# A change to a kernel

A Trainium2 kernel in Tile. Each change is traced through the code before it is run; then its result is given, and at the end why.

## The inputs

From the reference program:

~~~python
kernel_name = 'mk_adaln_ffn_d1_seqx_r2_178a76'
~~~

The reference program's inputs, by name, type and shape:

~~~text
x: float32 [2, 2048, 512]
cond_1024: float32 [2, 512]
L0_cond_weight: float32 [512, 512]
L0_ffn_gate_w: float32 [2, 512]
L0_ffn_w1: float32 [2, 512, 2048]
L0_ffn_b1: float32 [2, 2048]
L0_ffn_w2: float32 [2, 2048, 512]
L0_ffn_b2: float32 [2, 512]
L0_ffn_sw1: float32 [512, 2048]
L0_ffn_sb1: float32 [2048]
L0_ffn_sw2: float32 [2048, 512]
L0_ffn_sb2: float32 [512]
~~~

## The kernel

This version passes the check below. Parts that the changes do not touch are left out, as marked.

~~~python
import math
from contextlib import ExitStack
import concourse.bass as bass
import concourse.tile as tile
from concourse import mybir
from concourse.bass import ts
from concourse._compat import with_exitstack
F32 = mybir.dt.float32
I32 = mybir.dt.int32
AF = mybir.ActivationFunctionType
ALU = mybir.AluOpType
@with_exitstack
def kernel_body(
    ctx: ExitStack,
    tc: tile.TileContext,
    xT: bass.AP,
    x: bass.AP,
    condT: bass.AP,
    cw: bass.AP,
    gate: bass.AP,
    w1: bass.AP,
    w2: bass.AP,
# ... lines 23 to 27 left out
):
    nc = tc.nc
    P = 128
    D, N = xT.shape
    B = condT.shape[2]
    E = gate.shape[0]
    H = sw1.shape[1]
    assert E == 2
    KD = D // P
    K2 = KD // 2
    T = 512
    NT = N // T
    TPB = NT // B
    NB = N // P
    HC = H // P
    H2 = HC // 2
    GC = 4
    NG = H // (GC * P)
    U = 2 * T
    NU = N // U
    NLARGE = NU - 1
    MID = NLARGE * U
    MID2 = MID + T
    SMALL = MID2 + 2 * P
    NSMALL = 3
    L = SMALL + NSMALL * P
    NS = L // P
    SCALE = 1.0 / math.sqrt(D)
    EPS = 1e-8
    TIE = 2.0 ** -25
# ... lines 58 to 60 left out
    const = ctx.enter_context(tc.tile_pool(name="const", bufs=1))
    wpool = ctx.enter_context(tc.tile_pool(name="wpool", bufs=3))
    work = ctx.enter_context(tc.tile_pool(name="work", bufs=1))
    dram = ctx.enter_context(tc.tile_pool(name="dram", bufs=1, space=bass.MemoryType.DRAM))
    psum = ctx.enter_context(tc.tile_pool(name="psum", bufs=4, space=bass.MemoryType.PSUM))
    def bank(tag, name):
        return psum.tile([P, T], F32, tag=tag, name=name)
    def io(name, shape=None):
        return work.tile(shape or [P, D], F32, tag="io", name=name, bufs=4)
    zs_all = work.tile([P, 7, K2, T], F32, tag="zs", name="zs_all")
    B11, T1, T2, T4, B21, B22, B12 = range(7)
    def zslot(i, W=T):
        return zs_all[:, i].rearrange("p k w -> p (k w)")[:, : K2 * W].rearrange("p (k w) -> p k w", k=K2)
    zD = dram.tile([N + P, D], F32, name="zD")
    zTD = [dram.tile([P, KD, U], F32, name=f"zTD{u}") for u in range(NU)]
    accD = dram.tile([N + P, D], F32, name="accD")
    s1S = dram.tile([1, H2, P, 4, K2, P], F32, name="s1S")
    s2S = dram.tile([1, 4, P, H2, D // 2], F32, name="s2S")
    s1E = dram.tile([E, H2, P, 4, K2, P], F32, name="s1E")
    s2E = dram.tile([E, 4, P, H2, D // 2], F32, name="s2E")
    H4 = H2 // 2
    LV = ("A11", "A12", "A22", "S1", "S2", "S3", "S4")
    w2S = dram.tile([1, 7, P, 4, H4, P], F32, name="w2S")
    w2E = dram.tile([E, 7, P, 4, H4, P], F32, name="w2E")
    zeroR = dram.tile([E, D], F32, name="zeroR")
    zeroC = dram.tile([E, P, KD], F32, name="zeroC")
    cond_sb = const.tile([P, KD, B], F32, name="cond_sb")
    nc.sync.dma_start(cond_sb, condT)
    cw_sb = wpool.tile([P, KD, D], F32, tag="w2", name="cw_sb")
    cw_v = cw.rearrange("(k p) o -> p k o", p=P)
    xT_v = xT.rearrange("(k p) n -> p k n", p=P)
    xt = {}
    def load_xT(u):
        xt[u] = work.tile([P, KD, U], F32, tag=f"h{u % 2}", name=f"xt{u}")
        for t in range(2):
            nc.sync.dma_start(xt[u][:, :, ts(t, T)], xT_v[:, :, u * U + t * T : u * U + (t + 1) * T])
    ones = const.tile([P, P], F32, name="ones")
    nc.vector.memset(ones, 1.0)
    xt[0] = work.tile([P, KD, U], F32, tag="h0", name="xt0")
    half = K2 * P
    for k in range(K2):
        nc.sync.dma_start(cw_sb[:, k, :half], cw_v[:, k, :half])
        nc.scalar.dma_start(xt[0][:, k, :T], xT_v[:, k, :T])
    nc.sync.dma_start(cw_sb[:, K2:, :half], cw_v[:, K2:, :half])
    nc.scalar.dma_start(xt[0][:, K2:, :T], xT_v[:, K2:, :T])
    nc.sync.dma_start(cw_sb[:, :, half:], cw_v[:, :, half:])
    nc.scalar.dma_start(xt[0][:, :K2, T:], xT_v[:, :K2, T:U])
    nc.sync.dma_start(xt[0][:, K2:, T:], xT_v[:, K2:, T:U])
    b1_sb = const.tile([P, E + 1, HC], F32, name="b1_sb")
    nc.scalar.dma_start(b1_sb, b1T.rearrange("e p c -> p e c"))
    b2_sb = wpool.tile([P, D], F32, tag="w1", name="b2_sb")
    nc.scalar.dma_start(b2_sb[: E + 1, :], b2)
    load_xT(1)
    gate_sb = wpool.tile([P, E, D], F32, tag="w1", name="gate_sb")
    nc.sync.dma_start(gate_sb, gate.unsqueeze(0).to_broadcast([P, E, D]))
    idle = bank("pa", "idle")
    for _ in range(9):
        nc.tensor.matmul(idle[:, :P], ones, ones, start=True, stop=True)
    ident = const.tile([P, P], F32, name="ident")
    nc.gpsimd.memset(ident, 0.0)
    nc.gpsimd.affine_select(
        out=ident, in_=ident, compare_op=ALU.not_equal, fill=1.0,
        base=0, pattern=[[-1, P]], channel_multiplier=1,
    )
    before = const.tile([P, P], F32, name="before")
    nc.gpsimd.memset(before, 0.0)
    nc.gpsimd.affine_select(
        out=before, in_=before, compare_op=ALU.is_ge, fill=1.0,
        base=0, pattern=[[-1, P]], channel_multiplier=1,
    )
    zero_rows = io("zero_rows")
    nc.vector.memset(zero_rows, 0.0)
    nc.gpsimd.dma_start(zD[N:, :], zero_rows)
    nc.gpsimd.dma_start(accD[N:, :], zero_rows)
    tok_i = const.tile([P, NB], I32, name="tok_i")
    nc.gpsimd.iota(tok_i, pattern=[[P, NB]], base=0, channel_multiplier=1)
    tok_f = const.tile([P, NB], F32, name="tok_f")
    nc.vector.tensor_copy(tok_f, tok_i)
    col_i = const.tile([P, P], I32, name="col_i")
    nc.gpsimd.iota(col_i, pattern=[[1, P]], base=0, channel_multiplier=0)
    col_f = const.tile([P, P], F32, name="col_f")
    nc.vector.tensor_copy(col_f, col_i)
    pad_f = const.tile([P, 1], F32, name="pad_f")
    nc.vector.tensor_scalar(pad_f, tok_f[:, :1], float(N + 1), None, add)
    def sums(o, a11, a12, a21, a22):
        s1, s2, s3, s4 = o
        nc.vector.tensor_add(s1, a21, a22)
        nc.vector.tensor_sub(s2, s1, a11)
        nc.vector.tensor_sub(s3, a11, a21)
        nc.vector.tensor_sub(s4, a12, s2)
    ys = const.tile([P, KD, B], F32, name="ys")
    nc.vector.tensor_scalar_mul(ys, cond_sb, SCALE)
    cws = work.tile([P, B, KD, D], F32, tag="O", name="cws")
    def modulate(b, parts=(slice(0, D),)):
        for part in parts:
            for k in range(KD):
                nc.vector.tensor_scalar_mul(cws[:, b, k, part], cw_sb[:, k, part], ys[:, k, b : b + 1])
    def halves(w):
        return [w[:, j * K2 : (j + 1) * K2, i * K2 * P : (i + 1) * K2 * P] for i in range(2) for j in range(2)]
    def sums0(b, tile):
        sums([tile[:, i] for i in range(4)], *halves(cws[:, b]))
        return tile
    modulate(0, (slice(0, half), slice(half, D)))
    cwS = {0: sums0(0, wpool.tile([P, 4, K2, K2 * P], F32, tag="w2", name="cwS0"))}
    ys2 = const.tile([P, KD, B], F32, name="ys2")
    nc.vector.tensor_mul(ys2, ys, ys)
    cw2 = wpool.tile([P, KD, D], F32, tag="w2", name="cw2")
    dd = const.tile([P, KD, B], F32, name="dd")
    bsum = const.tile([P, KD], F32, name="bsum")
    def modulation_parts():
        for k in range(KD):
            nc.scalar.activation(cw2[:, k, :], cw_sb[:, k, :], AF.Square)
        var = const.tile([P, KD, B], F32, name="var")
        pd = bank("po", "pd")
        for k in range(KD):
            nc.tensor.matmul(pd[:B, :D], ys2[:, k, :], cw2[:, k, :], start=(k == 0), stop=(k == KD - 1))
        vr = work.tile([P, D], F32, tag="zrow", name="vr", bufs=2)
        nc.vector.tensor_scalar_add(vr[:B, :], pd[:B, :D], EPS)
        yield
        pv = bank("po", "pv")
        for o in range(KD):
            nc.tensor.transpose(pv[:, ts(o, B)], vr[:B, ts(o, P)], ident[:B, :B])
        nc.vector.tensor_copy(var.rearrange("p k b -> p (k b)"), pv[:, : KD * B])
        root = const.tile([P, KD, B], F32, name="root")
        nc.scalar.activation(root, var, AF.Sqrt)
        d0 = const.tile([P, KD, B], F32, name="d0")
        nc.vector.reciprocal(d0, root)
        nt = const.tile([P, KD, B], F32, name="nt")
        nc.vector.tensor_mul(nt, d0, d0)
        nc.vector.tensor_mul(nt, nt, var)
        nc.vector.tensor_scalar(nt, nt, -0.5, 1.5, ALU.mult, add)
        nc.vector.tensor_mul(dd, d0, nt)
        yield
        pb = bank("po", "pb")
        for o in range(KD):
            nc.tensor.matmul(
                pb[:, o : o + 1], b2_sb[: E + 1, ts(o, P)], ones[: E + 1, :1], start=True, stop=True
            )
        nc.vector.tensor_copy(bsum, pb[:, :KD])
        yield
    modulation = modulation_parts()
    gdiff = work.tile([P, D], F32, tag="zrow", name="gdiff", bufs=2)
    def job1(e, c):
        r = work.tile([P, KD, 2, P], F32, tag="cr", name="r1", bufs=2)
        for i in range(2):
            nc.gpsimd.dma_start(
                r[:, :, i, :], w1[e][:, ts(c + i * H2, P)].rearrange("(k p) h -> p k h", p=P)
            )
        def make():
            o = work.tile([P, 4, K2, P], F32, tag="zp", name="o1")
            lo, hi = slice(0, K2), slice(K2, KD)
            sums([o[:, i] for i in range(4)], r[:, lo, 0], r[:, hi, 0], r[:, lo, 1], r[:, hi, 1])
            nc.sync.dma_start(s1E[e, c], o)
        return make
    def split_twice(todo):
        def load(src, q, *_):
            r = wpool.tile([P, 4, D], F32, tag="w2", name="jobr")
            nc.gpsimd.dma_start(r, src.rearrange("(j k q p) d -> q p (j k) d", p=P, q=H4, k=2)[q])
            return r
        def group(l0, x, y):
            s2_, s3_, s1_, s4_ = (y[:, l0 : l0 + x(0, 0).shape[1], i] for i in range(4))
            sums((s1_, s2_, s3_, s4_), x(0, 0), x(1, 0), x(0, 1), x(1, 1))
        def keep(dst, q, l0, n, y):
            for i in range(4):
                nc.sync.dma_start(dst[l0 : l0 + n].rearrange("l p m q d -> q m p l d")[q, i], y[:, :, i])
        held = load(*todo[0])
        yield
        a, b = slice(0, D // 2), slice(D // 2, D)
        for i, (src, q, dst, store, then) in enumerate(todo):
            r = held
            S = wpool.tile([P, 4, 2, D // 2], F32, tag="w2", name="jobs")
            sums([S[:, i] for i in range(4)], r[:, 0:2, a], r[:, 2:4, a], r[:, 0:2, b], r[:, 2:4, b])
            for k in range(2):
                nc.sync.dma_start(store.rearrange("s p (k q) d -> q k p s d", q=H4)[q, k], S[:, :, k])
            yield
            for l in (0, 2):
                y = work.tile([P, 2, 4, P], F32, tag="cs", name="y", bufs=2)
                group(0, lambda k, m: S[:, l : l + 2, k, ts(m, P)], y)
                keep(dst, q, 3 + l, 2, y)
            if i + 1 < len(todo):
                held = load(*todo[i + 1])
            yield
            y = S.rearrange("p s k d -> p (s k d)")[:, : 12 * P].rearrange("p (l m d) -> p l m d", l=3, m=4)
            rj = r.rearrange("p (j k) d -> p j k d", k=2)
            group(0, lambda k, m: rj[:, :, k, ts(m, P)], y)
            group(2, lambda k, m: rj[:, 1:2, k, D // 2 + m * P : D // 2 + (m + 1) * P], y)
            keep(dst, q, 0, 3, y)
            if then:
                yield
                then(q, r)
            yield
    part = {}
    rb1 = const.tile([P, E, HC], F32, name="rb1")
    nc.vector.tensor_scalar_max(rb1, b1_sb[:, :E, :], 0.0)
    zero_late = []
    def zeros_add(e, q, r):
        if q == 0:
            part[e] = work.tile([P, D], F32, tag="zrow", name=f"part{e}", bufs=2)
        for i in range(4):
            s = rb1[:, e, i * H4 + q : i * H4 + q + 1]
            if q == 0 and i == 0:
                nc.vector.tensor_scalar_mul(part[e], r[:, i, :], s)
            else:
                nc.vector.scalar_tensor_tensor(part[e], r[:, i, :], s, part[e], ALU.mult, add)
        if q == H4 - 1:
            zero_late.append(lambda: zeros_end(e))
    def zeros_end(e):
        pc = bank("pa", f"pcr{e}")
        nc.tensor.matmul(pc[:1, :D], ones[:, :1], part[e], start=True, stop=True)
        row = io(f"crow{e}")
        nc.vector.tensor_copy(row[:1, :], pc[:1, :D])
        nc.gpsimd.dma_start(zeroR[1 - e].unsqueeze(0), row[:1, :])
        pc = bank("pa", f"pcc{e}")
        for o in range(KD):
            nc.tensor.matmul(pc[:, o : o + 1], part[e][:, ts(o, P)], ones[:, :1], start=True, stop=True)
        col = const.tile([P, KD], F32, name=f"ccol{e}")
        nc.vector.tensor_copy(col, pc[:, :KD])
        nc.gpsimd.dma_start(zeroC[1 - e], col)
    class Jobs:
        def __init__(self, jobs):
            self.jobs, self.make = jobs, None
        def step(self, more=True):
            make, self.make = self.make, (self.jobs.pop(0)() if self.jobs and more else None)
            if make:
                make()
    expert_jobs = Jobs([lambda e=e, c=c: job1(e, c) for e in range(E) for c in range(H2)])
    split_jobs = [(sw2, q, w2S[0], s2S[0], None) for q in range(H4)]
    for e in range(E):
        split_jobs += [
            (w2[e], q, w2E[e], s2E[e], lambda q, r, e=e: zeros_add(e, q, r)) for q in range(H4)
        ]
    def split_hooks(n):
        steps = split_twice([split_jobs.pop(0) for _ in range(n)])
        def step():
            for f in zero_late[:]:
                zero_late.remove(f)
                f()
            next(steps, None)
        hooks = {c: [step] for c in range(H2 - 1)}
        hooks.update({("in", c): [step] for c in range(H2 - 1)})
        return hooks
    score = const.tile([P, NB], F32, name="score")
    mask = const.tile([P, NB], F32, name="mask")
    zt = {}
    def rows_of(u, j, tag="pa"):
        pt = bank(tag, f"pt{u}_{j}")
        for k in range(KD):
            nc.tensor.transpose(pt[:, ts(k, P)], zt[u][:, k, ts(j, P)], ident)
        zr = io(f"zr{u}_{j}")
        nc.scalar.copy(zr, pt)
        junk = work.tile([P, D], F32, tag="zp", name=f"junk{u}_{j}")
        c = u * (U // P) + j
        nc.vector.scalar_tensor_tensor(
            junk, zr, 1.0, gdiff, ALU.mult, ALU.mult, accum_out=score[:, c : c + 1],
        )
        nc.gpsimd.dma_start(zD[ts(c, P), :], zr)
    def z_sums(W=T):
        z = [zslot(i, W) for i in range(7)]
        nc.vector.tensor_sub(z[T1], z[B12], z[B11])
        nc.vector.tensor_sub(z[T2], z[B22], z[T1])
        nc.vector.tensor_sub(z[B12], z[B22], z[B12])
        nc.vector.tensor_sub(z[T4], z[B21], z[T2])
    def load_z(u):
        for slot, k, t in ((B11, 0, 0), (B21, K2, 0), (B22, K2, T), (B12, 0, T)):
            nc.gpsimd.dma_start(zslot(slot), zTD[u][:, k : k + K2, t : t + T])
    lo, hi, t0, t1 = slice(0, K2), slice(K2, KD), slice(0, T), slice(T, U)
    def z_unit(u):
        b = u * U // (N // B)
        x_ = xt[u]
        z_ = zt[u] = work.tile([P, KD, U], F32, tag=f"h{2 + u % 2}", name=f"zt{u}")
        rows = list(range(U // P)) if u > 0 else []
        a11, a12, a21, a22 = halves(cws[:, b])
        s1, s2, s3, s4 = (cwS[b][:, i] for i in range(4))
        x11, x12, x21, x22 = x_[:, lo, t0], x_[:, lo, t1], x_[:, hi, t0], x_[:, hi, t1]
        x1, x2, x4 = (
            work.tile([P, K2, T], F32, tag=tag, name=f"x{i}_{u}", bufs=2)
            for i, tag in ((1, "cr"), (2, "cr"), (4, "cs"))
        )
        def product(tag, j, a, x, ps=None):
            start = ps is None
            if rows:
                rows_of(u - 1, rows.pop(0), "po" if j in (6, 7, 4, 3) else "pa")
            if start:
                ps = [bank(tag, f"z{j}_{u}_{i}") for i in range(K2)]
            for k in range(K2):
                for i in range(K2):
                    nc.tensor.matmul(
                        ps[i], a[:, k, ts(i, P)], x[:, k, :],
                        start=(start and k == 0), stop=(k == K2 - 1), skip_group_check=not start,
                    )
            return ps
        def temps(tag):
            return [work.tile([P, T], F32, tag=tag, name=f"z{tag}{u}_{i}", bufs=2) for i in range(K2)]
        def scaled(o, i, k):
            nc.scalar.mul(o, i, dd[:, k, b : b + 1])
        c1, u2, u3 = temps("s1"), temps("u2"), temps("u3")
        p1 = product("po", 1, a11, x11)
        for i in range(K2):
            nc.scalar.copy(c1[i], p1[i])
        nc.vector.tensor_sub(x1, x12, x11)
        nc.vector.tensor_sub(x2, x22, x1)
        nc.vector.tensor_sub(x12, x22, x12)
        nc.vector.tensor_sub(x4, x21, x2)
        product("po", 2, a12, x21, p1)
        if u == 0:
            next(modulation)
        p6 = product("pa", 6, s2, x2)
        for i in range(K2):
            nc.vector.tensor_add(u2[i], p6[i], c1[i])
        if u == 0:
            next(modulation)
        for i in range(K2):
            scaled(z_[:, i, t0], p1[i], i)
        p7 = product("pa", 7, s3, x12)
        for i in range(K2):
            nc.vector.tensor_add(u3[i], p7[i], u2[i])
        if u == 0:
            next(modulation)
        if u == NU - 1:
            z_sums()
            first[0][1]()
        p5 = product("po", 5, s1, x1)
        for i in range(K2):
            nc.vector.tensor_add(z_[:, K2 + i, t1], p5[i], u3[i])
            scaled(z_[:, K2 + i, t1], z_[:, K2 + i, t1], K2 + i)
        if u == 0:
            modulate(1)
        if u == NU - 1:
            first[1][1]()
        if u == 1:
            cwS[1] = sums0(1, wpool.tile([P, 4, K2, K2 * P], F32, tag="w2", name="cwS1"))
        p4 = product("pa", 4, a22, x4)
        for i in range(K2):
            nc.vector.tensor_add(z_[:, K2 + i, t0], p4[i], u3[i])
            scaled(z_[:, K2 + i, t0], z_[:, K2 + i, t0], K2 + i)
        nc.gpsimd.dma_start(zTD[u][:, :, t0], z_[:, :, t0])
        product("po", 3, s4, x22, p5)
        for i in range(K2):
            nc.vector.tensor_add(z_[:, i, t1], p5[i], u2[i])
            scaled(z_[:, i, t1], z_[:, i, t1], i)
        nc.gpsimd.dma_start(zTD[u][:, :, t1], z_[:, :, t1])
        for j in rows:
            rows_of(u - 1, j)
    def shared_a1(c):
        return sw1[:, ts(c, P)].rearrange("(k p) h -> p k h", p=P)
    def made(c):
        w = wpool.tile([P, 14, P], F32, tag="w1", name=f"w1m_{c}")
        a21 = work.tile([P, K2, P], F32, tag="hs", name=f"a21_{c}", bufs=2)
        nc.sync.dma_start(w[:, 0:4, :], shared_a1(c))
        nc.sync.dma_start(w[:, 4:6, :], shared_a1(c + H2)[:, K2:, :])
        nc.sync.dma_start(a21, shared_a1(c + H2)[:, :K2, :])
        def make():
            sums([w[:, 6 + 2 * i : 8 + 2 * i] for i in range(4)], w[:, 0:2], w[:, 2:4], a21, w[:, 4:6])
            nc.gpsimd.dma_start(s1S[0, c].rearrange("p s k h -> p (s k) h"), w[:, 6:14])
        return w, make
    first = []
    for u in range(NU):
        if u == NU - 1:
            first += [made(c) for c in range(2)]
        z_unit(u)
        if u + 2 < NU:
            load_xT(u + 2)
        if u == 0:
            nc.vector.tensor_sub(gdiff, gate_sb[:, 1, :], gate_sb[:, 0, :])
        if u == 1:
            load_z(0)
    def small(name, shape=None, dtype=F32):
        return const.tile(shape or [P, 1], dtype, name=name)
    def sort_parts():
        nc.vector.tensor_scalar(mask, score, TIE, None, ALU.is_gt)
        yield
        pr = bank("pa", "pr")
        nc.tensor.matmul(pr[:, :NB], before, mask, start=True, stop=True)
        r1 = small("r1", [P, NB])
        nc.vector.tensor_copy(r1, pr[:, :NB])
        pc = bank("pa", "pc")
        nc.tensor.matmul(pc[:, :NB], ones, mask, start=True, stop=True)
        tot = small("tot", [P, NB])
        nc.vector.tensor_copy(tot, pc[:, :NB])
        yield
        run = tot
        s = 1
        while s < NB:
            nxt = small(f"run{s}", [P, NB])
            nc.vector.tensor_copy(nxt[:, :s], run[:, :s])
            nc.vector.tensor_add(nxt[:, s:], run[:, s:], run[:, : NB - s])
# ... lines 447 to 471 left out
        NPC = NLARGE + 2 + NSMALL
# ... lines 473 to 481 left out
        def step(acc, r, at, by, name):
            jump = small(name, [P, NB])
            nc.vector.tensor_scalar(jump, r, at, by, ALU.is_ge, ALU.mult)
            nc.vector.tensor_add(acc, acc, jump)
        def line(name, of, by, plus):
            v = small(name)
            nc.vector.tensor_scalar(v, of, by, plus, ALU.mult, add)
            return v
# ... lines 490 to 494 left out
        by = line("by0", ua, -1.0, float(MID + T))
        nc.vector.tensor_sub(by, by, tb)
        step(pos0, r0, ua, by, "j0")
        at = small("at1")
# ... lines 499 to 503 left out
        at = line("at2", ua, -1.0, float(MID))
# ... lines 505 to 525 left out
        yield
        pi = bank("po", "pi")
        G = 4
        for c0 in range(0, NB + G, G):
# ... lines 530 to 535 left out
            if c0 < NB:
                at_lo = io(f"at_lo{c0}", [P, G, P])
                at_hi = io(f"at_hi{c0}", [P, G, NS])
                for i in range(G):
                    c = c0 + i
# ... lines 541 to 556 left out
    def begin_late(n):
        for i in range(min(n, len(late))):
            if not isinstance(late[i], list):
                late[i] = [late[i]()]
    def run_late(n, ahead=2):
        begin_late(n)
        for _ in range(min(n, len(late))):
            late.pop(0)[0]()
        begin_late(ahead)
    def unit(name, W, src, bias, row, hooks, after):
        V = 2 * W
        def half_bank(tag, name):
            return bank(tag, name)[:, :W]
        weights, a2, d2, ws, split = src
        h11, h22, h21, h12 = (
            work.tile([P, H2, W], F32, tag=f"h{i}", name=f"h{i}{name}") for i in range(4)
        )
        Q = W // 2
        def quarter(x):
            return x.rearrange("p k w -> p (k w)").rearrange("p (c q) -> p c q", q=Q)
        places = [quarter(zslot(i, W)) for i in range(7)]
        class Operand:
            def __init__(self, x, at):
                left, right = slice(0, Q), slice(Q, W)
                b11, b12, b21, b22 = x[:, :H4, left], x[:, :H4, right], x[:, H4:, left], x[:, H4:, right]
                t1, t2, t4 = (places[i] for i in at[:3])
                t3 = places[at[3]] if len(at) > 3 else b12
                self.of = {"a11": b11, "S1": t1, "S2": t2, "S3": t3, "a22": t4, "a12": b21, "S4": b22}
                self.sums = [
                    lambda: nc.vector.tensor_sub(t1, b12, b11),
                    lambda: nc.vector.tensor_sub(t2, b22, t1),
                    lambda: nc.vector.tensor_sub(t3, b22, b12),
                    lambda: nc.vector.tensor_sub(t4, b21, t2),
                ]
        if split is not None:
            x1 = Operand(h11, (0, 1, 2, 3))
        last = None
        ws = list(ws) + [weights(c) for c in range(len(ws), 2)]
        for c in range(H2):
# ... lines 596 to 602 left out
            def product(ps, wi, zi, start, stop, w=w):
                for k in range(K2):
                    nc.tensor.matmul(
                        ps, w[:, wi + k, :], zslot(zi, W)[:, k, :],
                        start=(start and k == 0), stop=(stop and k == K2 - 1),
                        skip_group_check=not start,
                    )
            def temp(tag):
                return work.tile([P, W], F32, tag=tag, name=f"{tag}{name}_{c}", bufs=2)
            def relu(o, i, half, c=c):
                hc = c + half * H2
                nc.scalar.activation(o, i, AF.Relu, bias=bias[:, hc : hc + 1], scale=1.0)
            s1, u2, u3 = temp("s1"), temp("u2"), temp("u3")
            p1 = half_bank("pa", f"p1{name}_{c}")
            product(p1, 0, B11, True, True)
            nc.scalar.copy(s1, p1)
            if last is not None:
                last()
            p6 = half_bank("pa", f"p6{name}_{c}")
            product(p6, 8, T2, True, True)
            nc.vector.tensor_add(u2, p6, s1)
            product(p1, 2, B21, False, True)
            relu(h11[:, c, :], p1, 0)
            for f in hooks.get(("in", c), ()):
                f()
            p7 = half_bank("pa", f"p7{name}_{c}")
            product(p7, 10, B12, True, True)
            nc.vector.tensor_add(u3, p7, u2)
            p5 = half_bank("po", f"p5{name}_{c}")
            product(p5, 6, T1, True, True)
            nc.vector.tensor_add(h22[:, c, :], p5, u3)
            relu(h22[:, c, :], h22[:, c, :], 1)
            p4 = half_bank("pa", f"p4{name}_{c}")
            product(p4, 4, T4, True, True)
            nc.vector.tensor_add(h21[:, c, :], p4, u3)
            relu(h21[:, c, :], h21[:, c, :], 1)
            def last(c=c, p5=p5, u2=u2, product=product, relu=relu):
                product(p5, 12, B22, False, True)
                nc.vector.tensor_add(h12[:, c, :], p5, u2)
                relu(h12[:, c, :], h12[:, c, :], 0)
            if c > 0:
# ... lines 644 to 646 left out
        if split is not None:
            for f in x1.sums:
                f()
        last()
        run_late(len(late))
        o_t = work.tile([P, KD, V], F32, tag="O", name=f"o{name}")
        lo, hi, t0, t1 = slice(0, K2), slice(K2, KD), slice(0, W), slice(W, V)
        o11, o12, o21, o22 = o_t[:, lo, t0], o_t[:, lo, t1], o_t[:, hi, t0], o_t[:, hi, t1]
        def at(name):
            for f in hooks.get(name, ()):
                f()
        left, right = slice(0, D // 2), slice(D // 2, D)
        def layer2_once():
            def product(tag, j, wsrc, h, ps=None):
                w = wpool.tile([P, H2, D // 2], F32, tag="w2", name=f"w2{name}_{j}")
                nc.sync.dma_start(w, wsrc)
                start = ps is None
                if start:
                    ps = [half_bank(tag, f"q{j}{name}_{i}") for i in range(K2)]
                for c in range(H2):
                    for i in range(K2):
                        nc.tensor.matmul(
                            ps[i], w[:, c, ts(i, P)], h[:, c, :],
                            start=(start and c == 0), stop=(c == H2 - 1), skip_group_check=not start,
                        )
                return ps
            def block_sums(o, x0, x1):
                for c in range(0, H2, 2):
                    nc.vector.tensor_sub(o[:, c : c + 2, :], x0[:, c : c + 2, :], x1[:, c : c + 2, :])
            def tt(o, ps, v):
                for i in range(K2):
                    nc.vector.tensor_add(o[:, i], ps[i], v[:, i])
            def stt(o, ps, b, v):
                for i in range(K2):
                    nc.vector.scalar_tensor_tensor(o[:, i], ps[i], b[:, i : i + 1], v[:, i], add, add)
            q1 = product("po", 1, a2(0)[:, :, left], h11)
            for i in range(K2):
                nc.scalar.copy(o22[:, i], q1[i])
            at("m0")
            block_sums(h11, h12, h11)
            q3 = product("pa", 3, d2(3), h22)
            for i in range(K2):
                nc.scalar.copy(o12[:, i], q3[i])
            product("po", 2, a2(1)[:, :, left], h21, q1)
            for i in range(K2):
                nc.scalar.activation(o11[:, i], q1[i], AF.Identity, bias=row[:, i : i + 1], scale=1.0)
            block_sums(h12, h22, h12)
            at("m1")
            block_sums(h22, h22, h11)
            q7 = product("pa", 7, d2(2), h12)
            block_sums(h21, h21, h22)
            q6 = product("po", 6, d2(1), h22)
            at("m2")
            tt(o21, q6, o22)
            nc.vector.tensor_add(o12, o12, o21)
            tt(o21, q7, o21)
            q5 = product("po", 5, d2(0), h11)
            at("m3")
            stt(o22, q5, row[:, K2:], o21)
            stt(o12, q5, row[:, :K2], o12)
            q4 = product("pa", 4, a2(1)[:, :, right], h21)
            at("m4")
            stt(o21, q4, row[:, K2:], o21)
        def parts(l):
            if l[0] == "S":
                blocks = d2(int(l[1]) - 1)
            else:
                blocks = a2(int(l[2]) - 1)[:, :, right if l == "A22" else left]
            return blocks, split(LV.index(l))
        def layer2_twice():
            c1, c2 = (work.tile([P, K2, W], F32, tag="cr", name=f"c{i}{name}", bufs=2) for i in range(2))
            places.append(quarter(c1))
            def difference(o, x0, x1):
                return [
                    lambda c=c: nc.vector.tensor_sub(o[:, c : c + 2, :], x0[:, c : c + 2, :], x1[:, c : c + 2, :])
                    for c in range(0, H2, 2)
                ]
            x3, x2 = Operand(h22, (4, 5, 6, 7)), Operand(h21, (0, 1, 2, 3))
            x5, x7 = Operand(h11, (4, 5, 6, 7)), Operand(h12, (1, 2, 3))
            x6, x4 = Operand(h22, (4, 5, 6)), Operand(h21, (1, 2, 3))
            def plus(o, x, b=None):
                if b is None:
                    return [lambda: nc.vector.tensor_add(o, o, x)]
                return [
                    lambda i=i: nc.vector.scalar_tensor_tensor(
                        o[:, i], o[:, i], b[:, i : i + 1], x[:, i], add, add
                    )
                    for i in range(K2)
                ]
            def seven(step, l, x, o, fill):
                blocks, sums_of = parts(l)
                w = {}
                t = wpool.tile([P, 4, H4, P], F32, tag="w2", name=f"w2{name}_{step}_0")
                nc.sync.dma_start(t[:, 0], blocks[:, :H4, :P])
                nc.sync.dma_start(t[:, 1:], sums_of[:, :3])
                w.update({m: t[:, i] for i, m in enumerate(("a11", "S2", "S3", "S1"))})
                t = wpool.tile([P, 3 * H4 * P], F32, tag="w2", name=f"w2{name}_{step}_1")
                both = t[:, : 2 * H4 * P].rearrange("p (c d) -> p c d", d=2 * P)
                nc.sync.dma_start(both, blocks[:, H4:, :])
                w["a12"], w["a22"] = both[:, :, :P], both[:, :, P:]
                w["S4"] = t[:, 2 * H4 * P :].rearrange("p (c d) -> p c d", d=P)
                nc.sync.dma_start(w["S4"], sums_of[:, 3])
                o11, o12, o21, o22 = (o[:, i, j * Q : (j + 1) * Q] for i in range(2) for j in range(2))
                fill, n = list(fill), 0
                def product(m, tag=None, ps=None):
                    start = ps is None
                    if start:
                        ps = bank(tag, f"{m}{name}_{step}")[:, :Q]
                    for c in range(H4):
                        nc.tensor.matmul(
                            ps, w[m][:, c, :], x.of[m][:, c, :],
                            start=(start and c == 0), stop=(c == H4 - 1), skip_group_check=not start,
                        )
                    return ps
                def more():
                    nonlocal n
                    n += 1
                    upto = -(-len(fill) * n // 7)
                    for f in fill[len(done) : upto]:
                        f()
                        done.append(f)
                    at(("n", step, n))
                def temp(tag):
                    return work.tile([P, Q], F32, tag=tag, name=f"{tag}{name}_{step}", bufs=2)
                done = []
                s1, u2, u3 = temp("s1"), temp("u2"), temp("s1")
                p1 = product("a11", "po")
                nc.scalar.copy(s1, p1)
                more()
                p5 = product("S1", "po")
                more()
                p6 = product("S2", "pa")
                nc.vector.tensor_add(u2, p6, s1)
                more()
                p7 = product("S3", "pa")
                nc.vector.tensor_add(u3, p7, u2)
                nc.vector.tensor_add(o22, p5, u3)
                more()
                p4 = product("a22", "pa")
                nc.vector.tensor_add(o21, p4, u3)
                more()
                product("a12", ps=p1)
                nc.scalar.copy(o11, p1)
                more()
                product("S4", ps=p5)
                nc.vector.tensor_add(o12, p5, u2)
                more()
            at("m0")
            rlo, rhi = row[:, :K2], row[:, K2:]
            seven(1, "A11", x1, o21, x3.sums)
            seven(3, "S4", x3, o12, difference(h11, h12, h11) + x2.sums)
            seven(2, "A12", x2, o11, difference(h12, h22, h12) + x5.sums)
            seven(5, "S1", x5, o22, difference(h22, h22, h11) + x7.sums)
            at("m2")
            seven(7, "S3", x7, c1, difference(h21, h21, h22) + x6.sums)
            seven(6, "S2", x6, c2, x4.sums + plus(o12, o22) + plus(o22, c1) + plus(o11, o21, rlo))
            at("m3")
            seven(4, "A22", x4, c2, plus(o21, c2) + plus(o12, o21, rlo)
                  + plus(o22, o21, rhi) + plus(o21, c1))
            at("m4")
            for f in plus(o21, c2, rhi):
                f()
        if split is None:
            layer2_once()
        else:
            layer2_twice()
        def put(j):
            then = after(j)
            def rest():
                pt = bank("pa", f"po{name}_{j}")
                for k in range(KD):
                    nc.tensor.transpose(pt[:, ts(k, P)], o_t[:, k, ts(j, P)], ident)
                then(pt)
            return rest
# ... lines 821 to 823 left out
    def piece(name, zt, n, load, bias, hooks, after):
        po = [bank("po", f"po{name}_{j}") for j in range(n // P)]
        prev = None
        def layer2(wt, h, g, thens=None):
            for j in range(n // P):
                for c in range(GC):
                    nc.tensor.matmul(
                        po[j], h[:, c, ts(j, P)], wt[:, c, :],
                        start=(g == 0 and c == 0), stop=(g == NG - 1 and c == GC - 1),
                    )
                if thens:
                    thens[j](po[j])
        for g in range(NG):
            wa, wb = load(g)
            h = work.tile([P, GC, T], F32, tag=f"h{g % 2}", name=f"h{name}_{g}")
            for c in range(GC):
                ph = bank("pa", f"ph{name}_{g}_{c}")
                for k in range(KD):
                    nc.tensor.matmul(
# ... lines 843 to 857 left out
    def hosted(name, zt, load, bias, after):
        W = 2 * P
        po = []
        ws = [load(0, W)]
        def step(c):
# ... lines 863 to 865 left out
            if c == 0:
                po.append(bank("po", f"po{name}"))
            h = work.tile([P, 2, P], F32, tag="hs", name=f"h{name}_{c}", bufs=2)
            ph = bank("pa", f"ph{name}_{c}")
            for i in range(2):
                for k in range(KD):
# ... lines 872 to 880 left out
            def second():
                for i in range(2):
                    at = KD * W + i * D
                    nc.tensor.matmul(
                        po[0], h[:, i, :], w[:, at : at + D],
                        start=(c == 0 and i == 0), stop=(c == H2 - 1 and i == 1),
                    )
                if c == H2 - 1:
                    after(0)(po[0])
            box[name] = second
        hooks = {("in", c): [lambda c=c: step(c)] for c in range(H2)}
        hooks.update({c: [lambda: box.pop(name)()] for c in range(H2)})
        return hooks
    def shared_after(u):
        def after(j):
            c = u * (U // P) + j
            xr = io(f"xr{c}")
            nc.gpsimd.dma_start(xr, x[ts(c, P), :])
            def then(pt):
                nc.vector.tensor_add(xr, pt, xr)
                nc.gpsimd.dma_start(accD[ts(c, P), :], xr)
            return then
        return after
    def stored(a1, d1, name):
        def weights(c):
            w = wpool.tile([P, 14, P], F32, tag="w1", name=f"w1{name}_{c}")
            nc.sync.dma_start(w[:, 0:4, :], a1(c))
            nc.sync.dma_start(w[:, 4:6, :], a1(c + H2)[:, K2:, :])
            nc.sync.dma_start(w[:, 6:14, :], d1(c))
            return w, lambda: None
        return weights
    def shared_weights(u):
        return made if u == 0 else stored(
            shared_a1, lambda c: s1S[0, c].rearrange("p s k h -> p (s k) h"), f"s{u}"
        )
    def shared_src(u, ws):
        return (
            shared_weights(u),
            lambda i: sw2.rearrange("(i c p) d -> i p c d", p=P, i=2)[i],
            lambda s: s2S[0, s],
            ws,
            lambda l: w2S[0, l],
        )
    pieces = [(k * U, U) for k in range(NLARGE)] + [(MID, T), (MID2, 2 * P)]
    pieces += [(SMALL + j * P, P) for j in range(NSMALL)]
    def begin(k):
# ... lines 927 to 930 left out
        b1p = work.tile([P, HC], F32, tag="b1p", name=f"b1p{k}", bufs=3)
        nc.sync.dma_start(b1p, b1T[bass.ds(ev, 1), :, :].rearrange("e p c -> p (e c)"))
        if pieces[k][1] >= T:
            zero = work.tile([P, KD], F32, tag="zc", name=f"zc{k}", bufs=2)
            nc.sync.dma_start(zero, zeroC[bass.ds(ev, 1)].rearrange("e p k -> p (e k)"))
        else:
            zero = work.tile([P, D], F32, tag="zrow", name=f"zrow{k}", bufs=2)
            nc.sync.dma_start(zero, zeroR[bass.ds(ev, 1), :].to_broadcast([P, D]))
        return ev, b1p, zero
    def gather(r, c):
        nc.gpsimd.indirect_dma_start(
            out=r, out_offset=None, in_=zD[:, :],
            in_offset=bass.IndirectOffsetOnAxis(ap=box["idx"][:, c : c + 1], axis=0),
        )
    def turn(name, rows, to):
        for q in range(KD):
            pt = bank("pa", f"pst{name}_{q}")
            for j, r in enumerate(rows):
                nc.tensor.transpose(pt[:, ts(j, P)], r[:, ts(q, P)], ident)
            nc.scalar.copy(to(q), pt[:, : len(rows) * P])
    def prepare_unit(k):
        s0, n = pieces[k]
        W = n // 2
        slots = {(0, 0): B11, (1, 0): B21, (1, 1): B22, (0, 1): B12}
        def m0():
            rows = []
            for i in range(2):
                t = work.tile([P, 2, D], F32, tag="cs", name=f"rows{k}_{i}", bufs=2)
                rows += [t[:, 0], t[:, 1]]
            rows += [work.tile([P, D], F32, tag="u3", name=f"row{k}_{i}", bufs=2) for i in range(2)]
            rows += [io(f"zr{k}_{j}") for j in range(2)]
            rows = rows[: n // P]
            for j, r in enumerate(rows):
                gather(r, s0 // P + j)
            box["rows"] = rows
        def half(t):
            rows = box["rows"][t * (W // P) : (t + 1) * (W // P)]
            turn(f"{k}_{t}", rows, lambda q: zslot(slots[q // K2, t], W)[:, q % K2, :])
        return {
            "m0": [m0, lambda: box.update(b=begin(k))],
            ("n", 4, 1): [lambda: half(0)],
            ("n", 4, 3): [lambda: half(1)],
            ("n", 4, 6): [lambda: z_sums(W)],
        }
    def prepare_rows(k, key, tile_of, at0, at1):
        s0, n = pieces[k]
        def first():
            zt = tile_of()
            rows = [io(f"zr{k}_{j}") for j in range(n // P)]
            for j, r in enumerate(rows):
                gather(r, s0 // P + j)
            box[key] = zt, rows, begin(k)
        def second():
            zt, rows, _ = box[key]
            turn(f"{k}", rows, lambda q: zt[:, q, :n])
        return {at0: [first], at1: [second]}
    def zp_tile():
        return work.tile([P, KD, 2 * P], F32, tag="zp", name="zp")
    def merge(*ds):
        out = {}
        for d in ds:
            for k, v in d.items():
                out.setdefault(k, []).extend(v)
        return out
    def routed_after(k, zero=None):
        def after(j):
            c = pieces[k][0] // P + j
            at = bass.IndirectOffsetOnAxis(ap=box["idx"][:, c : c + 1], axis=0)
            ar = io(f"ar{c}")
            nc.gpsimd.indirect_dma_start(out=ar, out_offset=None, in_=accD[:, :], in_offset=at)
            if zero is not None:
                nc.vector.tensor_add(ar, ar, zero)
            def then(pt):
                nc.vector.tensor_add(ar, pt, ar)
                nc.gpsimd.indirect_dma_start(out=out[:, :], out_offset=at, in_=ar, in_offset=None)
            return then
        return after
    LARGE, HALF, SMALLS = NLARGE, NLARGE + 1, NLARGE + 2
    def sort_step():
        next(sort, None)
    def routed_weights(k, ev):
        one = one_of(ev)
        return stored(
            lambda c: w1[one, :, ts(c, P)].rearrange("e (k p) h -> p (e k) h", p=P),
            lambda c: s1E[one, c].rearrange("e p s k h -> p (e s k) h"),
            f"r{k}",
        )
    def one_of(ev):
        return bass.ds(ev, 1)
    def first_weights(get):
        def do():
            weights = get()
            box["ws"] = [weights(c) for c in range(3)]
        return {"m2": [do]}
    def next_routed(k):
        return merge(prepare_unit(k), first_weights(lambda: routed_weights(k, box["b"][0])))
    def next_small(k, at0=("n", 3, 1), at1=("n", 4, 5)):
        return prepare_rows(k, "zp", zp_tile, at0, at1)
# ... lines 1029 to 1050 left out
    def hosted_small(k):
        zp, _, (ev, b1s, zrow) = box["zp"]
        own = one_of(ev)
        def load(c, W):
            w = wpool.tile([P, KD * W + 2 * D], F32, tag="w2", name=f"ws{k}_{c}")
            nc.sync.dma_start(
                w[:, : KD * W].rearrange("p (k h) -> p k h", k=KD),
                w1[own, :, ts(c, W)].rearrange("e (k p) h -> p (e k) h", p=P),
            )
            nc.sync.dma_start(
                w[:, KD * W :].rearrange("p (c d) -> p c d", c=2),
                w2[own, ts(c, W), :].rearrange("e (c p) d -> p (e c) d", p=P),
            )
            return w
# ... lines 1065 to 1087 left out
    def load(g):
        at = 2 * (g % 3)
        a = zs_all[:, at : at + 2].rearrange("p s k w -> p (s k w)").rearrange("p (k h) -> p k h", k=KD)
        nc.sync.dma_start(a, w1[one, :, ts(g, GC * P)].rearrange("e (k p) h -> p (e k) h", p=P))
        c = wpool.tile([P, GC, D], F32, tag="w2", name=f"w2l_{g}")
        nc.sync.dma_start(c, w2[one, ts(g, GC * P), :].rearrange("e (c p) d -> p (e c) d", p=P))
        return a, c
    piece("l", zt, n, load, b1p, {}, routed_after(HALF, zrow))
    run_late(len(late))
def kernel(x, cond_1024, L0_cond_weight, L0_ffn_gate_w, L0_ffn_w1, L0_ffn_b1,
# ... lines 1098 to 1102 left out
    B, S, D = a["x"].shape
    P = 128
    KD = D // P
    E, H = a["L0_ffn_b1"].shape
    def rows_to_partitions(m):
        return m.reshape(m.shape[0], -1, P).transpose(2, 1, 0)
# ... lines 1109 to 1125 left out
    for name, v in ins:
        v = np.ascontiguousarray(v)
        arrays[name] = v
        args.append(nc.dram_tensor(name, v.shape, mybir.dt.from_np(v.dtype), kind="ExternalInput").ap())
    args.append(nc.dram_tensor("out", (B * S + P, D), F32, kind="ExternalOutput").ap())
# ... lines 1131 to 1136 left out
~~~

## The check

Each version is built for the chip and then run in the instruction-level simulator with its race detector on. The run must end, and the outputs must be finite and agree with the reference within bounds. A version can fail by a data race, a semaphore race, a deadlock, NaN or inf, wrong values, a read of memory that it has not written, or a refusal by the build. The simulator fills memory that was never written with NaN and refuses most reads of bytes that still belong to an earlier tile. Tile gives a tile its slot at its first write; tiles of one tag take their slots in the order in which the code first writes them, while other ready work may be reordered; a deadlock over slots is found when the kernel is built.

## Change 1, to the kernel above

~~~diff
--- before.py
+++ after.py
@@ -102,10 +102,10 @@
         nc.sync.dma_start(cw_sb[:, k, :half], cw_v[:, k, :half])
         nc.scalar.dma_start(xt[0][:, k, :T], xT_v[:, k, :T])
     nc.sync.dma_start(cw_sb[:, K2:, :half], cw_v[:, K2:, :half])
-    nc.scalar.dma_start(xt[0][:, K2:, :T], xT_v[:, K2:, :T])
-    nc.sync.dma_start(cw_sb[:, :, half:], cw_v[:, :, half:])
-    nc.scalar.dma_start(xt[0][:, :K2, T:], xT_v[:, :K2, T:U])
-    nc.sync.dma_start(xt[0][:, K2:, T:], xT_v[:, K2:, T:U])
+    nc.gpsimd.dma_start(xt[0][:, K2:, :T], xT_v[:, K2:, :T])
+    nc.scalar.dma_start(cw_sb[:, :, half:], cw_v[:, :, half:])
+    nc.sync.dma_start(xt[0][:, :K2, T:], xT_v[:, :K2, T:U])
+    nc.scalar.dma_start(xt[0][:, K2:, T:], xT_v[:, K2:, T:U])
     b1_sb = const.tile([P, E + 1, HC], F32, name="b1_sb")
     nc.scalar.dma_start(b1_sb, b1T.rearrange("e p c -> p e c"))
     b2_sb = wpool.tile([P, D], F32, tag="w1", name="b2_sb")
@@ -128,10 +128,6 @@
         out=before, in_=before, compare_op=ALU.is_ge, fill=1.0,
         base=0, pattern=[[-1, P]], channel_multiplier=1,
     )
-    zero_rows = io("zero_rows")
-    nc.vector.memset(zero_rows, 0.0)
-    nc.gpsimd.dma_start(zD[N:, :], zero_rows)
-    nc.gpsimd.dma_start(accD[N:, :], zero_rows)
     tok_i = const.tile([P, NB], I32, name="tok_i")
     nc.gpsimd.iota(tok_i, pattern=[[P, NB]], base=0, channel_multiplier=1)
     tok_f = const.tile([P, NB], F32, name="tok_f")
@@ -150,6 +146,8 @@
         nc.vector.tensor_sub(s4, a12, s2)
     ys = const.tile([P, KD, B], F32, name="ys")
     nc.vector.tensor_scalar_mul(ys, cond_sb, SCALE)
+    ys2 = const.tile([P, KD, B], F32, name="ys2")
+    nc.vector.tensor_mul(ys2, ys, ys)
     cws = work.tile([P, B, KD, D], F32, tag="O", name="cws")
     def modulate(b, parts=(slice(0, D),)):
         for part in parts:
@@ -160,10 +158,8 @@
     def sums0(b, tile):
         sums([tile[:, i] for i in range(4)], *halves(cws[:, b]))
         return tile
-    modulate(0, (slice(0, half), slice(half, D)))
-    cwS = {0: sums0(0, wpool.tile([P, 4, K2, K2 * P], F32, tag="w2", name="cwS0"))}
-    ys2 = const.tile([P, KD, B], F32, name="ys2")
-    nc.vector.tensor_mul(ys2, ys, ys)
+    modulate(0, (slice(0, half),))
+    cwS = {0: wpool.tile([P, 4, K2, K2 * P], F32, tag="w2", name="cwS0")}
     cw2 = wpool.tile([P, KD, D], F32, tag="w2", name="cw2")
     dd = const.tile([P, KD, B], F32, name="dd")
     bsum = const.tile([P, KD], F32, name="bsum")
@@ -251,7 +247,6 @@
             yield
     part = {}
     rb1 = const.tile([P, E, HC], F32, name="rb1")
-    nc.vector.tensor_scalar_max(rb1, b1_sb[:, :E, :], 0.0)
     zero_late = []
     def zeros_add(e, q, r):
         if q == 0:
@@ -357,20 +352,39 @@
         p1 = product("po", 1, a11, x11)
         for i in range(K2):
             nc.scalar.copy(c1[i], p1[i])
-        nc.vector.tensor_sub(x1, x12, x11)
-        nc.vector.tensor_sub(x2, x22, x1)
-        nc.vector.tensor_sub(x12, x22, x12)
-        nc.vector.tensor_sub(x4, x21, x2)
+        sub_ = nc.vector.tensor_sub
+        if u == 0:
+            sub_(x1, x12, x11)
+            modulate(0, (slice(half, D),))
+            nc.vector.tensor_add(s1, a21, a22)
+            sub_(s2, s1, a11)
+            sub_(s3, a11, a21)
+            sub_(x2, x22, x1)
+            sub_(x12, x22, x12)
+            sub_(s4, a12, s2)
+            sub_(x4, x21, x2)
+        else:
+            sub_(x1, x12, x11)
+            sub_(x2, x22, x1)
+            sub_(x12, x22, x12)
+            sub_(x4, x21, x2)
         product("po", 2, a12, x21, p1)
+        def rest1():
+            for i in range(K2):
+                scaled(z_[:, i, t0], p1[i], i)
+        def rest5(p5):
+            for i in range(K2):
+                nc.vector.tensor_add(z_[:, K2 + i, t1], p5[i], u3[i])
+                scaled(z_[:, K2 + i, t1], z_[:, K2 + i, t1], K2 + i)
         if u == 0:
+            p5 = product("po", 5, s1, x1)
             next(modulation)
         p6 = product("pa", 6, s2, x2)
         for i in range(K2):
             nc.vector.tensor_add(u2[i], p6[i], c1[i])
         if u == 0:
             next(modulation)
-        for i in range(K2):
-            scaled(z_[:, i, t0], p1[i], i)
+        rest1()
         p7 = product("pa", 7, s3, x12)
         for i in range(K2):
             nc.vector.tensor_add(u3[i], p7[i], u2[i])
@@ -379,10 +393,9 @@
         if u == NU - 1:
             z_sums()
             first[0][1]()
-        p5 = product("po", 5, s1, x1)
-        for i in range(K2):
-            nc.vector.tensor_add(z_[:, K2 + i, t1], p5[i], u3[i])
-            scaled(z_[:, K2 + i, t1], z_[:, K2 + i, t1], K2 + i)
+        if u > 0:
+            p5 = product("po", 5, s1, x1)
+        rest5(p5)
         if u == 0:
             modulate(1)
         if u == NU - 1:
@@ -422,6 +435,11 @@
             load_xT(u + 2)
         if u == 0:
             nc.vector.tensor_sub(gdiff, gate_sb[:, 1, :], gate_sb[:, 0, :])
+            nc.vector.tensor_scalar_max(rb1, b1_sb[:, :E, :], 0.0)
+            zero_rows = io("zero_rows")
+            nc.vector.memset(zero_rows, 0.0)
+            nc.gpsimd.dma_start(zD[N:, :], zero_rows)
+            nc.gpsimd.dma_start(accD[N:, :], zero_rows)
         if u == 1:
             load_z(0)
     def small(name, shape=None, dtype=F32):
~~~

### Trace

1. The diff, in order.
   - Start-up loads: four DMAs into `xt[0]` and `cw_sb` change issuing queue; the slices stay the same.
   - `zero_rows` (tag `io`) and its stores to `zD[N:]` and `accD[N:]` move after `z_unit(0)`.
   - `ys2` moves up.
   - `modulate(0)` now covers only the first column half. `cwS[0]` (tag `w2`) is an unfilled tile.
   - `rb1`'s write moves after unit 0.
   - `z_unit`: for u = 0 the second half of `cws`, the four weight sums and the x sums are interleaved.
   - `rest1` and `rest5` are defined. For u = 0, `p5` (tag `po`) is produced before the first `next(modulation)`.

2. Queues. `xt[0][:, K2:, :T]` is a plain fp32 DMA, legal on GpSimd. The other three sit on sync or scalar. Every slice of both tiles is still loaded once: `[:, :K2, T:]`, `[:, K2:, T:]`, and `cw_sb[:, :, half:]`. By the Trainium skill's DMA page a shared queue is no substitute for the wait on a DMA's completion, but Tile adds a wait at each reader. This closes.

3. Weights. `halves` iterates i (columns) outside and j (k) inside, so a11 and a12 lie in columns 0:256 and a21 and a22 in 256:512. Does `product("po", 1, a11, x11)` read an unwritten half? No, `modulate(0, (slice(0, half),))` wrote columns 0:256. a21 and a22 are first read by `tensor_add(s1, a21, a22)`, after `modulate(0, (slice(half, D),))`. `product 2` reads a12, which is also in the first half.

4. Sums. Old: s1=a21+a22, s2=s1-a11, s3=a11-a21, s4=a12-s2. The inline version is the same. For x, x1 reads x12 before `sub_(x12, x22, x12)` overwrites it, x2 uses x1, and x4 uses x2. Values are unchanged. `half` is the outer integer 256; the nested `def half` belongs to `prepare_unit`.

5. Tag `w2`, three slots. First writes run cw_sb, then cwS0 (in the u = 0 branch), then cw2 (in the first `next`). cwS1 is fourth and waits for cw_sb, whose last reader is `modulate(1)`, before it in the code. No cycle there.

6. Moved writes. `rb1` is read in `zeros_add`, which runs in later hooks. `zD[N:]` is read by gathers from `zD[:, :]`, long after unit 0. `ys2` is written before `pd`. `zero_rows` takes an `io` slot and is released by its two stores. All close.

7. PSUM. `psum` has `bufs=4`, and `bank` gives one 2 KiB bank per tile, so tags `pa` and `po` hold 4 + 4 = 8 banks. `made` writes `w[:, 0:4]` from a KD-row view, so KD = 4 and K2 = 2. In the old unit 0 the `po` tiles are p1 (2), pd, pv, pb, p5 (2). With p1 live, pd and pv take the third and fourth; pb reuses pd's after `vr` reads it. That fits.

8. New unit 0 in `po` order: p1[0], p1[1], p5[0], p5[1], pd, pv, pb. The fifth tile, pd, needs one of the first four released. What releases p1? Its last reader is `rest1`, `scaled(z_[:, i, t0], p1[i], i)`, that is `nc.scalar.mul(o, i, dd[:, k, b : b + 1])`. `dd` is written by `tensor_mul(dd, d0, nt)`, from `var`, from `pv`, from `vr`, which reads pd. So p1 waits for pd and pd cannot take p1's bank.

9. Can p5 be released instead? Its accessors are product 5, the add in `rest5`, product 3 accumulating into it, and the last `tensor_add(z_[:, i, t1], p5[i], u2[i])`. None of these reads `dd` as an operand: u2 comes from p6 and c1, u3 from p7 and u2. Pure data flow would let ready work run past pd, finish product 3 and free p5. That requires moving p6, p7, p4 and product 3 ahead of the blocked pd matmuls.

10. The detour also passes through `z_`. The `rest5` add writes `z_[:, K2 + i, t1]`, while the first write of `zt0` in the code is `rest1`'s `scaled`, which needs `dd`. A tile receives its slot at its first write. If that is the code's first write, the `rest5` add has no memory until `dd` exists, p5 stays held, and the loop closes: pd → p5 release → z_ slot → dd → pv → pd. If a later write may take the slot first, the slot does not close the detour. The printed lines do not settle which.

11. Remaining uses of `po`. For u > 0, p5 is still produced after p7, with no modulation tiles, so p1 (2) + p5 (2) plus the `rows_of` banks follow the previous order. `rows_of(u - 1, …, "po")` is called before new banks are taken, as before. Nothing new there.

12. Weighing. Values, initialization, queues and SBUF tags all close. The one serious place is unit 0's `po` tag: all four banks are occupied by p1 and p5 when pd needs one. p1 cannot be freed before `dd`, and p5 is freed only at the end of the unit through writes to `z_`, whose code-first write itself waits for `dd`. The forecast is a slot deadlock at build. Doubt remains because a scheduler free to give `z_` its slot at a later write could escape it.

Verdict before the run: it deadlocks (chance of passing: 33 in 100).

### Result

The version deadlocked.

~~~text
DeadlockException: Deadlock detected!
Tile xt2_276 (needed by I-277, InstDMACopy from kernel.py::96) is waiting for a slot of tag 'h0' of pool 'work' (bufs=1); all of that tag's slots are held by xt0_91.
Tile pd_202 (needed by I-203, InstMatmult from kernel.py::172) is waiting for a slot of tag 'po' of pool 'psum' (bufs=4); all of that tag's slots are held by z1_0_0_167, z1_0_1_168, z5_0_0_191, z5_0_1_192.
If the tiles on a line above must be live at the same time, raise bufs= for their tag or give some of them another tag.
  line 1149, in kernel: with tile.TileContext(nc) as tc:
~~~

## Trying a fix

Step 8 found it: `pd_202` (I-203) is the fifth `po` bank, and `z1_0_0_167`, `z1_0_1_168`, `z5_0_0_191` and `z5_0_1_192` hold four. `xt2_276` (I-277) starves behind it on `xt0_91`. `pd` and `pv`, which feed `dd`, need banks outside `po`; early `p5` can stay.

~~~diff
--- before.py
+++ after.py
@@ -168,5 +168,5 @@
             nc.scalar.activation(cw2[:, k, :], cw_sb[:, k, :], AF.Square)
         var = const.tile([P, KD, B], F32, name="var")
-        pd = bank("po", "pd")
+        pd = bank("pa", "pd")
         for k in range(KD):
             nc.tensor.matmul(pd[:B, :D], ys2[:, k, :], cw2[:, k, :], start=(k == 0), stop=(k == KD - 1))
@@ -174,5 +174,5 @@
         nc.vector.tensor_scalar_add(vr[:B, :], pd[:B, :D], EPS)
         yield
-        pv = bank("po", "pv")
+        pv = bank("pa", "pv")
         for o in range(KD):
             nc.tensor.transpose(pv[:, ts(o, B)], vr[:B, ts(o, P)], ident[:B, :B])
~~~

Tag `pa` now runs idle, pd, p6 (2), pv, p7 (2), p4 (2) in unit 0. pv reuses idle's bank, p7 those of pd and p6_0, p4 those of p6_1 and pv; none of these releases waits for a later bank. `dd` then frees p1, and pb takes a p1 bank in `po`. PSUM stays at eight banks. The remaining risk is a second fault in later units or the moved zero stores, hidden until now, but their traced order closes. Chance of passing: 88 in 100.

The patched version passed the check.

The run confirms that `pd` and `pv` in tag `pa` let unit 0 finish, with `p5` still early and `pb` left in `po`; it was not run on a chip. The patch cures the fault and takes back no part of the change. It gives up some slack: `pv` now waits for `idle`'s bank and p7 for those of `pd` and p6. Neither line was tested alone, and no further place needs mending.

## Why change 1 failed

The bank count comes from `bufs=4`. Before the change, p5 was produced after `pd`, `pv` and `pb`, so p1 left two `po` banks for them, and `pb` could reuse the bank of `pd` once `vr` was written.

On a chip. The build stops while the instructions are being ordered, so no program exists and nothing reaches a chip.

The trace in hindsight. The forecast of a deadlock was right and reached the cause. Step 8 decided p1's part of it, with the `po` order and the path from `pd` to p1's release; step 10 did not find why p5 stays too.

Step 9 is false in "requires moving p6, p7, p4 and product 3": p4 is not needed. Product 3 follows the `rest5` add, which needs u3 (p7 and u2, from p6), and the last add needs only p5 and u2. Step 5 is too narrow in saying that cwS1 waits for cw_sb: cw2 is last read by `pd`'s matmuls, ahead of `modulate(1)` in the code, so its slot can serve cwS1 too; the conclusion of step 5 stands.

Step 10 left open whether a later write might give `z_` its slot first. The result settles that p5 was not released, but not that the slot of `z_` was the reason; the message does not name `z_`. The patched version passed with `p5` still ahead of the modulation tiles, so the early product alone was not the fault, but its sharing of `po` with `pd` and `pv`. Whether ready work may run past `pd`, on which steps 9, 10 and 12 turn, rested on a left-out line, `ctx.enter_context(tc.manual_schedule())`.

To carry over. When a product is moved ahead of other tiles of its PSUM tag, list that tag's first writes in the new order and check that each tile beyond `bufs` can get a bank whose release does not depend on that same tile, including through the slot of the tile that the releasing instruction writes.
